# A change to a kernel

A Trainium2 kernel in raw Bass. Each change is traced through the code before it is run; then its result is given, and at the end why.

## The inputs

From the reference program:

~~~python
kernel_name = 'mk_metaformer_d2_conv_nchw128_r4_e8d652'
~~~

The reference program's inputs, by name, type and shape:

~~~text
x: float32 [8, 32, 64, 64]
L0_conv_w1_real: float32 [32, 32, 32, 32]
L0_conv_w1_imag: float32 [32, 32, 32, 32]
L0_conv_w2_real: float32 [32, 32, 32, 32]
L0_conv_w2_imag: float32 [32, 32, 32, 32]
L0_ffn_gate_w: float32 [16, 32]
L0_ffn_gate_b: float32 [16]
L0_ffn_weight1: float32 [16, 33, 128]
L0_ffn_weight2: float32 [16, 129, 32]
L1_conv_w_d: float32 [32, 32, 9]
L1_conv_b_d: float32 [32]
L1_conv_w_u: float32 [32, 32, 9]
L1_conv_b_u: float32 [32]
L1_conv_w_r: float32 [32, 32, 9]
L1_conv_b_r: float32 [32]
L1_conv_w_l: float32 [32, 32, 9]
L1_conv_b_l: float32 [32]
L1_ffn_gate_w: float32 [16, 32]
L1_ffn_gate_b: float32 [16]
L1_ffn_weight1: float32 [16, 33, 128]
L1_ffn_weight2: float32 [16, 129, 32]
~~~

## The kernel

This version passes the check below. Parts that the changes do not touch are left out, as marked.

~~~python
from contextlib import ExitStack
import numpy as np
import concourse.bass as bass
from concourse import mybir
B, C, H, W = 8, 32, 64, 64
P = 128
BL, BH = P // C, B * C // P
TOK = H * W
KY = W // 2
NE, NHID = 16, 128
Q = 4
HO = H // Q
TAPS = 9
NT = TOK // P
BANK = 512
NW = 4
WRUN = W // NW
KYC = 4
NCH = KY // KYC
X8 = H // 2 // Q
WCOLS = 2 * X8 * KYC * 2 * C
NF = BH * TOK
LN_C_EPS, LN_T_EPS = (1e-6, 1e-6), 1e-5
MASKED = -3.0e38
F32 = mybir.dt.float32
BF16 = mybir.dt.bfloat16
ALU = mybir.AluOpType
ACT = mybir.ActivationFunctionType
AX_X = mybir.AxisListType.X
def build_kernel(nc, x_in, dft, wspec, conv_w, conv_b, gate_w, gate_b, w1, w2, b2, own, out):
    with ExitStack() as ctx:
        def sb(name, shape, dt=F32):
            return ctx.enter_context(nc.sbuf_tensor(name, shape, dt))
        def sem(name):
            return ctx.enter_context(nc.semaphore(name))
        RA, RB, RCD = sb("RA", [P, NF]), sb("RB", [P, NF]), sb("RCD", [P, 2 * NF])
        RC, RD = RCD[:, 0:NF], RCD[:, NF:2 * NF]
        RE = sb("RE", [P, 3 * WCOLS])
        PS = ctx.enter_context(nc.psum_tensor("PS", [P, 8, BANK], F32))
        dft_sb = sb("dft_sb", [P, 6, P])
        centre, ident, fwd_w, fwd_h, inv_h, inv_w = (dft_sb[:, i, :] for i in range(6))
# ... lines 42 to 67 left out
        s_gp, s_gpc = sem("gate_projected"), sem("gate_copied")
        s_cen, s_sq, s_sum = sem("ln_centred"), sem("squared"), sem("summed")
        s_xc, s_sqp = sem("centred_copied"), sem("squared_pool")
        s_std, s_rec, s_nrm = sem("std_ready"), sem("rstd_ready"), sem("ln_normed")
        s_full, s_da, s_dd = sem("group_full"), sem("group_drained_act"), sem("group_drained_dve")
        s_f2, s_xba, s_xbd = sem("spectrum_full"), sem("xb_written_act"), sem("xb_written_dve")
        s_mix, s_ma, s_md = sem("mixed"), sem("mix_drained_act"), sem("mix_drained_dve")
        s_t0, s_t1 = sem("products_re_turned"), sem("products_im_turned")
        s_tmp, s_comb = sem("products_im_copied"), sem("products_combined")
        s_if1, s_res = sem("image_full"), sem("residual_added")
        s_pr, s_lg = sem("projected"), sem("logits_scaled")
        s_ld, s_pm = sem("logits_drained"), sem("top8_of_quarter")
        s_mx, s_nm, s_rep = sem("top8_found"), sem("negmax_ready"), sem("top8_replaced")
        s_exp, s_rs, s_msk = sem("exps_ready"), sem("rsum_ready"), sem("weights_masked")
        s_ord = sem("weights_ordered")
        s_wt, s_wtd = sem("weights_turned"), sem("weights_scaled")
# ... lines 84 to 91 left out
        s_st, s_cv = sem("state_ready"), sem("conv_ready")
        s_row, s_arc = sem("row_fetched"), sem("row_archived")
        s_ph = [sem(f"columns_in{j}") for j in range(Q)]
        s_php = [sem(f"columns_in_pool{j}") for j in range(Q)]
        s_co = [sem(f"conv_out{i}") for i in range(NW)]
        s_cop = sem("conv_out_pool")
        s_x3, s_out = sem("conv_added"), sem("stored")
        N_SET, N_PAR = 6, 7
        def blk(region, n):
            return region[:, n * P:(n + 1) * P]
        def banks(b0, nb):
            return PS[:, b0:b0 + nb, :].rearrange("p k c -> p (k c)")
        XB = RB[:, :].rearrange("p (s x z r q b) -> p s x z r q b", s=2, x=X8, z=2 * KYC, r=2, q=Q)
        Z = RCD[:, :].rearrange("p (c x w n) -> p c x w n", c=NCH, x=X8, w=2)
        V = RA[:, :].rearrange("p (c x a r n) -> p c x a r n", c=NCH, x=X8, a=2, r=2)
        V_of_b = RA[:, :].rearrange("p (c m b) -> p c m b", c=NCH, b=B)
        WR = RE[:, :].rearrange("p (s a x y n) -> p s a x y n", s=3, a=2, x=X8, y=KYC)
        imtmp = RE[:, 0:2 * 1024].rearrange("p (s n) -> p s n", s=2)
        square = RE[:, 2 * WCOLS:3 * WCOLS].rearrange("p (s n) -> p s n", s=2)
        LT = RD[:, 0:TOK].rearrange("p (t h n) -> p t h n", h=BH, t=NT)
        L = (RB[:, 0:TOK], RC[:, 0:TOK])
        L2, E = RD[:, 0:TOK], RD[:, TOK:2 * TOK]
        WTOK = RE[:, 0:WCOLS].rearrange("p (t n) -> p t n", t=NT)
        XW = RD.rearrange("p (i b o v) -> p i b o v", i=Q, b=B, o=HO)
        XV = RE[:, 0:NF].rearrange("p (j b o v) -> p j b o v", j=Q, b=B, o=HO)
        XF = RB[:, :].rearrange("p (v j b o) -> p (v j) b o", v=HO, j=Q, b=B)
        CO = RD.rearrange("p (k i w t o) -> p k i w t o", k=NW, i=Q, w=WRUN, t=BH)
        X3 = RA[:, :].rearrange("p (k t i w o) -> p k t i w o", k=NW, t=BH, i=Q, w=WRUN)
        rowb = RE[:, NF:NF + 4 * P].rearrange("p (s b v) -> p s b v", s=4, b=B)
        def by_run(ap, k):
            return ap.rearrange("p (o i w) -> p i w o", o=HO, i=Q)[:, :, W - WRUN * (k + 1):W - WRUN * k, :]
        G_T1, G_T2, G_IF2, G_T3 = 0, 8, 16, 24
        G_LT = (32, 36)
        LN0, EX0 = (0, 16), (8, 24)
        LNS, EXS = (0, 12), (8, 20)
        def slot(j):
            return banks(2 * (j % 4), 2)
        def wait_drained(eng, j):
            eng.wait_ge(s_da, j // 2 + 1)
            if j >= 1:
                eng.wait_ge(s_dd, (j + 1) // 2)
        def wait_one_drained(eng, j):
            eng.wait_ge(s_dd if j % 2 else s_da, j // 2 + 1)
        def f1_pairs(g, i):
            o = RC.rearrange("p (t k r h) -> p t h r k", t=BH, k=KY, r=2)[:, g // 4, 16 * (g % 4):16 * (g % 4) + 16]
            return [(o, i.rearrange("p (h r k) -> p h r k", r=2, k=KY))]
        def t1_pairs(j):
            g = j - G_T1
            return [(RA[:, 1024 * g:1024 * g + 1024], slot(j))]
        def xb_pairs(c, bh):
            pairs = []
            for bl in range(BL):
                for q in range(Q):
                    i = PS[C * bl:C * bl + C, 2 * (c % 2) + bh, :].rearrange("p (z q r x) -> p q z r x", q=Q, r=2, x=X8)
                    o = XB[C * q:C * q + C, c % 2, :, :, :, q, bh * BL + bl].rearrange("p x z r -> p z r x")
                    pairs.append((o, i[:, q]))
            return pairs
        def z_bank(c, k):
            return RCD[:, 2048 * c + BANK * k:2048 * c + BANK * (k + 1)]
        def t2_pairs(j):
            c = j - G_T2
            pairs = []
            for bh in range(BH):
                o = RB[:, :].rearrange("p (t k b o) -> p t b k o", t=BH, k=KY, b=BL)[:, bh, :, KYC * c:KYC * c + KYC]
                i = slot(j)[:, BANK * bh:BANK * (bh + 1)].rearrange("p (b y o) -> p b y o", b=BL, y=KYC)
                pairs.append((o, i))
            return pairs
        def if2_pairs(j):
            g = j - G_IF2
            o = RA[:, :].rearrange("p (t h r k) -> p t k r h", t=BH, h=H, r=2)[:, g // 4, 8 * (g % 4):8 * (g % 4) + 8]
            return [(o, slot(j).rearrange("p (k r h) -> p k r h", k=8, r=2))]
        def t3_pairs(j):
            g = j - G_T3
            return [(RB[:, 1024 * g:1024 * g + 1024], slot(j))]
        def xw_pairs(g, i):
            i = i.rearrange("p (b o i v) -> p i b o v", b=BL, o=4, i=Q)
            return [(XW[:, k, :, 4 * (g % 4):4 * (g % 4) + 4, :].rearrange("p (b t) o v -> p t b o v", t=BH)[:, g // 4],
                     i[:, k]) for k in range(Q)]
        def ln_slot(g):
            return banks(2 * (g % 4), 2)
        def lt_pair(l, j):
            g = j - G_LT[l]
            if l == 0:
                return L[0][:, 1024 * g:1024 * g + 1024], slot(j)
            return by_run(L[1], g), slot(j).rearrange("p (i w o) -> p i w o", i=Q, w=WRUN)
        def part(x, l, g):
            if l == 0:
                return x[:, 1024 * g:1024 * g + 1024]
            return x.rearrange("p (h w) -> p h w", w=W)[:, :, W - WRUN * (g + 1):W - WRUN * g]
        CW = (E, RC[:, TOK:2 * TOK])
        def centred(l, g):
            return RB[:, 1024 * (7 - g):1024 * (8 - g)] if l else RA[:, 1024 * g:1024 * g + 1024]
        def row_count(s, t):
            return 127 * (s // 2) + 63 * (s % 2) + t + 1
        def row_at(image, s, q, u):
            if s % 2:
                q, u = HO - 1 - q, Q - 1 - u
            if image is XF:
                return XF[:, bass.ds(Q * q + u, 1)].rearrange("p a b o -> p (a b) o")
            qs = bass.ds(q, 1)
            if image is XW:
                return XW[:, u, :, qs, :].rearrange("p b o v -> p b (o v)")
            return XV[:, u, :, :, qs].rearrange("p b o v -> p b (o v)")
        SRC, DST = (XW, XW, XV, XF), (XW, XW, XF, XF)
        MOVED = (5, 5, 4, 2)
        def on_pool(n, m):
            return m == 3 or (m == 2 and n % 2 == 0)
        def wait_columns(eng, j):
            share = sum(on_pool(j, i) for i in range(Q))
            eng.wait_ge(s_ph[j], 16 * (Q * len(MOVED) - share))
            eng.wait_ge(s_php[j], 16 * share)
        def move_rows(eng, n, mine, sems):
            o1 = HO - sum(MOVED[:n])
            o0 = o1 - MOVED[n]
            eng.wait_ge(s_arc, 63 + 63 - Q * o0)
            for j in range(Q):
                for i in range(Q):
                    if mine(j, i):
                        eng.dma_start(XV[C * i:C * i + C, j, :, o0:o1, :],
                                      XW[C * j:C * j + C, i, :, o0:o1, :]).then_inc(sems[j], 16)
        def move_columns(eng, v0, v1, mine, done):
            k = NW - 1 - v0 // (HO // NW)
            w0 = Q * v0 % WRUN
            eng.wait_ge(s_arc, 3 * 63 + 63 - Q * v0)
            for i in range(Q):
                for bl in range(BL):
                    if mine(i, bl):
                        eng.dma_start(CO[C * bl:C * bl + C, k, i, w0:w0 + Q * (v1 - v0)],
                                      XF[C * i:C * i + C, Q * v0:Q * v1, BH * bl:BH * bl + BH, :]
                                      ).then_inc(done, 16)
        block = ctx.enter_context(nc.Block())
        @block.sync
        def _(sp):
            for g in range(8):
                sp.dma_start(RA[:, 1024 * g:1024 * g + 1024], x_in[:, 1024 * g:1024 * g + 1024]).then_inc(s_x[g], 16)
            for c in range(2):
                sp.dma_start(RE[:, WCOLS * c:WCOLS * (c + 1)], wspec[c]).then_inc(s_wc[c], 16)
            for o, i in ((conv_sb, conv_w), (convb_sb, conv_b), (gate_sb, gate_w), (gateb_sb, gate_b),
                         (w2_sb, w2), (b2_sb, b2), (own_sb, own)):
                sp.dma_start(o[:], i).then_inc(s_par, 16)
            sp.dma_start(w1_sb[:], w1[0]).then_inc(s_w1[0], 16)
            for c in range(2, NCH):
                if c == 2:
                    sp.wait_ge(s_sum, 8)
                else:
                    sp.wait_ge(s_mix, 4 * (c - 2))
                sp.dma_start(RE[:, WCOLS * (c % 3):WCOLS * (c % 3 + 1)], wspec[c]).then_inc(s_wc[c % 3], 16)
            sp.wait_ge(s_t0, NCH)
            sp.wait_ge(s_t1, NCH)
            sp.dma_start(RC, x_in).then_inc(s_xr, 16)
            sp.wait_ge(s_h, 1)
            sp.dma_start(w1_sb[:], w1[1]).then_inc(s_w1[1], 16)
            for n in range(len(MOVED)):
                move_rows(sp, n, lambda j, i: n < len(MOVED) - 1 or not on_pool(j, i), s_ph)
            for k in range(3):
                move_columns(sp, 12 - 4 * k, 16 - 4 * k, lambda i, bl: True, s_co[k])
            move_columns(sp, 2, 4, lambda i, bl: True, s_co[3])
            move_columns(sp, 0, 2, lambda i, bl: not on_pool(i, bl), s_co[3])
            for i in range(NW):
                sp.wait_ge(s_ad, 16 + 4 * (i + 1))
                sp.dma_start(out[:, 2048 * i:2048 * i + 2048], RA[:, 2048 * i:2048 * i + 2048]).then_inc(s_out, 16)
            sp.wait_ge(s_out, 16 * NW)
        @block.gpsimd
        def _(pool):
            pool.memset(RB[:, :], 0.0).then_inc(s_zero, 1)
            def squares(l):
                for g in range(1, 8, 2):
                    pool.wait_ge(s_xc, 8 * l + g + 1)
                    pool.wait_ge(s_sum, EX0[l] + g - 1)
                    xc = centred(l, g)
                    pool.tensor_tensor(square[:, 1, 0:1024], xc, xc, ALU.mult).then_inc(s_sqp, 1)
            squares(0)
            move_rows(pool, len(MOVED) - 1, on_pool, s_php)
            for k in range(NW):
                if k == NW - 1:
                    share = sum(on_pool(i, bl) for i in range(Q) for bl in range(BL))
                    move_columns(pool, 0, 2, on_pool, s_cop)
                    pool.wait_ge(s_cop, 16 * share)
                    pool.wait_ge(s_co[k], 16 * (2 * Q * BL - share))
                else:
                    pool.wait_ge(s_co[k], 16 * Q * BL)
                for bh in range(BH):
                    pool.tensor_tensor(X3[:, k, bh], CO[:, k, :, :, bh],
                                       by_run(RC[:, TOK * bh:TOK * (bh + 1)], k), ALU.add).then_inc(s_x3, 1)
            squares(1)
        @block.tensor
        def _(pe):
            def group(j, ins, rhs):
                for n, lhs in enumerate(ins):
                    if rhs is None:
                        m = pe.transpose(blk(slot(j), n), lhs, ident)
                    else:
                        m = pe.matmul(blk(slot(j), n), lhs, rhs, start=True, stop=True)
                m.then_inc(s_full, 1)
            def norm_tokens(ln, src, follow):
                def centre_group(g):
                    if ln == 0:
                        pe.wait_ge(s_x[g], 16)
                    else:
                        pe.wait_ge(s_ad, min(14 + g, 16))
                    if g >= 4:
                        pe.wait_ge(s_fd, 8 * ln + g - 3)
                    for n in range(8):
                        m = pe.matmul(blk(ln_slot(g), n), src(g, n), centre, start=True, stop=True)
                    m.then_inc(s_cen, 1)
# ... lines 297 to 303 left out
            def keep_warm(bank, n):
                for _ in range(n):
                    pe.matmul(PS[:, bank, 0:P], warm[:, :], warm[:, :], start=True, stop=True)
# ... lines 307 to 309 left out
            def dft_w(g):
                for n in range(8):
                    m = pe.matmul(blk(ln_slot(g), n), blk(RD, 8 * g + n), fwd_w, start=True, stop=True)
                return m
            norm_tokens(0, lambda g, n: blk(RA, 8 * g + n), dft_w)
            for g in range(8):
                if g < 4:
                    pe.wait_ge(s_fd, 8)
                else:
                    wait_one_drained(pe, G_T1 + g - 4)
                group(G_T1 + g, [blk(RC, 8 * g + n) for n in range(8)], None)
            def spectrum(c):
                if c == 0:
                    wait_drained(pe, G_T1 + 7)
                if c >= 2:
                    pe.wait_ge(s_xbd, c - 1)
                    pe.wait_ge(s_xba, c - 1)
                for bh in range(BH):
                    for y in range(KYC):
                        m = pe.matmul(blk(PS[:, 2 * (c % 2) + bh, :], y), blk(RA, bh * KY + c * KYC + y), fwd_h,
                                      start=True, stop=True)
                m.then_inc(s_f2, 1)
            def mix(c):
# ... lines 333 to 335 left out
                for k in range(4):
                    if c >= 1:
                        pe.wait_ge(s_md if k < 2 else s_ma, 2 * (c - 1) + k % 2 + 1)
                    for n in range(8):
                        x, y = divmod(8 * k + n, KYC)
# ... lines 341 to 351 left out
            for c in range(NCH):
                if c == 0:
                    pe.wait_ge(s_xbd, NCH)
                    pe.wait_ge(s_xba, NCH)
                pe.wait_ge(s_md, 2 * NCH if c else 2)
                pe.wait_ge(s_ma, 2 * NCH if c else 2)
                if c >= 2:
                    pe.wait_ge(s_comb, c - 1)
                    pe.wait_ge(s_tmp, c - 1)
                for w, s in ((0, s_t0), (1, s_t1)):
                    for x in range(X8):
                        m = pe.transpose(blk(banks(4 * (c % 2) + 2 * w, 2), x), Z[:, c, x, w], ident)
                    m.then_inc(s, 1)
            pe.wait_ge(s_comb, NCH)
            pe.wait_ge(s_tmp, NCH)
            for c in range(NCH):
                if c >= 4:
                    wait_one_drained(pe, G_T2 + c - 4)
                group(G_T2 + c, [V_of_b[:, c, :, b] for b in range(B)], None)
            for g in range(8):
                wait_drained(pe, G_T2 + 2 * (g % 4) + 1)
                wait_one_drained(pe, G_IF2 + g - 4)
                group(G_IF2 + g, [blk(RB, 8 * g + n) for n in range(8)], inv_h)
            for g in range(8):
                wait_drained(pe, G_IF2 + (3 if g < 4 else 7))
                wait_one_drained(pe, G_T3 + g - 4)
                group(G_T3 + g, [blk(RA, 8 * g + n) for n in range(8)], None)
            for g in range(8):
                wait_drained(pe, G_T3 + min(g + 4, 7))
                if g >= 4:
                    pe.wait_ge(s_res, g - 3)
                for n in range(8):
                    m = pe.matmul(blk(banks(2 * (g % 4), 2), n), blk(RB, 8 * g + n), inv_w, start=True, stop=True)
                m.then_inc(s_if1, 1)
            pe.wait_ge(s_res, 8)
            pe.wait_ge(s_par, 16 * N_PAR)
            for l in range(2):
                m = pe.matmul(PS[:, l, 0:BL * NE], centre, gate_sb[:, l, :], start=True, stop=True)
            m.then_inc(s_gp, 1)
            def experts(l):
                pe.wait_ge(s_gpc, 3)
                if l == 1:
                    pe.wait_ge(s_st, row_count(3, H - 1))
                for g in range(8):
                    if l == 1:
                        pe.wait_ge(s_x3, 2 * (g // 2) + 2)
                    if g >= 2:
                        pe.wait_ge(s_xc, 8 * l + g - 1)
                    for n in range(8):
                        t, bh = 8 * (g // 2) + n, g % 2
                        src = blk(RC, bh * NT + t) if l == 0 else blk(RA, 8 * g + n)
                        m = pe.matmul(PS[:, 4 * (g % 2) + n // 2, 192 * (n % 2):192 * (n % 2) + 192], src,
                                      proj[:, l, :], start=True, stop=True)
                    m.then_inc(s_pr, 1)
                for g in range(4):
                    pe.wait_ge(s_lg, 8 * l + 2 * g + 2)
                    if g % 2 == 0:
                        pe.wait_ge(s_xc, 8 * l + 7 + g // 2)
                    group(G_LT[l] + g, [LT[:, 8 * g + n].rearrange("p h n -> p (h n)") for n in range(8)], None)
                pe.wait_ge(s_ld, 4 * l + 4)
                keep_warm(0, 110)
                pe.wait_ge(s_rs, l + 1)
                pe.transpose(PS[0:1, 6, 0:P], rsum[:, :], ident).then_inc(s_rt, 1)
                def pool_tokens(g):
                    pe.wait_ge(s_wtd, 4 * l + g + 1)
                    for t in range(8 * g, 8 * g + 8):
                        for bh in range(BH):
                            m = pe.matmul(PS[:, 4 + bh, 0:P], blk(centred(l, 2 * (t // 8) + bh), t % 8), WTOK[:, t, :],
                                          start=(t == 0), stop=(t == NT - 1))
                    return m
                for g in range(4):
                    pe.wait_ge(s_ord if l else s_msk, g + 1)
                    if g >= 2:
                        pe.wait_ge(s_wtd, 4 * l + g - 1)
# ... lines 426 to 428 left out
                    if g == 1:
                        pe.wait_ge(s_rr, l + 1)
                        pe.matmul(PS[0:C, 7, 0:P], ones[:, :], rs_row[:, :], start=True, stop=True).then_inc(s_rb, 1)
                    if g >= 1:
                        pool_tokens(g - 1)
# ... lines 434 to 447 left out
                pe.transpose(PS[:, 4, 0:C], eout[:, :, :].rearrange("p b e -> p (b e)"),
                             ident[0:C, 0:C]).then_inc(s_ot, 1)
                keep_warm(3, 10)
                pe.wait_ge(s_os, l + 1)
                for k in range(16):
# ... lines 453 to 459 left out
                    pe.matmul(PS[:, 4 + k % 4, :], espread[:, BL * bh:BL * bh + BL, :].rearrange("p b o -> p (b o)"), rhs,
                              start=True, stop=True).then_inc(s_sc, 1)
            experts(0)
            def turn_rows(g):
                for n in range(8):
                    bl, hb = divmod(n, 2)
                    m = pe.transpose(blk(ln_slot(g), n), blk(RA, 8 * g + BL * hb + bl), ident)
                return m
# ... lines 468 to 471 left out
                def step(q, u):
                    pe.wait_ge(s_st, row_count(s, Q * q + u - 1))
                    for d in range(3):
                        m = pe.matmul(PS[:, u % 2, 0:P].rearrange("p (b v) -> p b v", b=B), conv_sb[:, s, d, :],
                                      state[:, (u + 1 + s) % 2, :, d:d + HO], start=(d == 0), stop=(d == 2))
                    m.then_inc(s_cv, 1)
                    for _ in range(4):
                        pe.matmul(PS[:, 2, 0:P], warm[:, :], warm[:, :], start=True, stop=True)
# ... lines 480 to 486 left out
        def _(act):
            act.dma_start(dft_sb[:], dft).then_inc(s_dft, 16)
            def root(n, first, width, eps):
                act.wait_ge(s_sum, n + 1)
                act.activation(std[:, first:first + width], sums[:, first:first + width], ACT.Sqrt, bias=eps,
                               scale=1.0 / C).then_inc(s_std, 1)
            def norm_tokens(ln, pairs):
                def drain_follower(g):
                    act.wait_ge(s_ff, 8 * ln + g + 1)
                    for o, i in pairs(g, ln_slot(g)):
                        m = act.copy(o, i)
                    m.then_inc(s_fd, 1)
                for g in range(8):
                    if g >= 4:
                        drain_follower(g - 4)
                    act.wait_ge(s_cen, 8 * ln + g + 1)
                    if LN0[ln] + g >= 2:
                        act.wait_ge(s_sum, LN0[ln] + g - 1)
                    act.activation(square[:, g % 2, 0:1024], ln_slot(g), ACT.Square).then_inc(s_sq, 1)
                    if g >= 1:
                        root(LN0[ln] + g - 1, 32 * (g - 1), 32, eps_sb[:, 0:1])
                root(LN0[ln] + 7, 224, 32, eps_sb[:, 0:1])
                for g in range(4, 8):
                    drain_follower(g)
            def drain(j, pairs):
                act.wait_ge(s_full, j + 1)
                for o, i in pairs(j):
                    m = act.copy(o, i)
                m.then_inc(s_da, 1)
            act.wait_ge(s_set, N_SET)
            norm_tokens(0, f1_pairs)
            for j in range(G_T1, G_T1 + 8, 2):
                drain(j, t1_pairs)
            def spread(c):
                act.wait_ge(s_f2, c + 1)
                if c == 0:
                    act.wait_ge(s_zero, 1)
                if c >= 2:
                    act.wait_ge(s_mix, 4 * (c - 1))
                for o, i in xb_pairs(c, 1):
                    m = act.copy(o, i)
                m.then_inc(s_xba, 1)
            spread(0)
            for c in range(NCH):
                if c + 1 < NCH:
                    spread(c + 1)
                for k in (2, 3):
                    act.wait_ge(s_mix, 4 * c + k + 1)
                    act.copy(z_bank(c, k), PS[:, 4 + k, :]).then_inc(s_ma, 1)
            for c in range(NCH):
                act.wait_ge(s_t1, c + 1)
                if c >= 2:
                    act.wait_ge(s_comb, c - 1)
                act.copy(imtmp[:, c % 2, :], banks(4 * (c % 2) + 2, 2)).then_inc(s_tmp, 1)
            for j in range(G_T2, G_T2 + 8, 2):
                drain(j, t2_pairs)
            for j in range(G_IF2, G_IF2 + 8, 2):
                drain(j, if2_pairs)
            for j in range(G_T3, G_T3 + 8, 2):
                drain(j, t3_pairs)
            def experts(l):
                for g in range(8):
                    act.wait_ge(s_pr, 8 * l + g + 1)
                    xc = PS[:, 4 * (g % 2):4 * (g % 2) + 4, 0:384].rearrange("p k (j n) -> p k j n", j=2)[:, :, :, 0:P]
                    t0, bh = 8 * (g // 2), g % 2
                    raw = PS[:, 4 * (g % 2):4 * (g % 2) + 4, 0:384].rearrange("p k (j n) -> p k j n", j=2)[:, :, :, P:]
                    act.copy(LT[:, t0:t0 + 8, bh, :].rearrange("p (k j) n -> p k j n", j=2), raw)
                    if g % 2 == 0:
                        act.wait_ge(s_sum, EX0[l] + g - 1)
                        act.activation(square[:, 0, 0:1024].rearrange("p (k j n) -> p k j n", k=4, j=2), xc,
                                       ACT.Square).then_inc(s_sq, 1)
                    act.copy(centred(l, g).rearrange("p (k j n) -> p k j n", k=4, j=2), xc).then_inc(s_xc, 1)
                    if g >= 1:
                        root(EX0[l] + g - 1, 32 * (g - 1), 32, eps_sb[:, 1:2])
                root(EX0[l] + 7, 224, 32, eps_sb[:, 1:2])
                for j in range(G_LT[l], G_LT[l] + 4):
                    act.wait_ge(s_full, j + 1)
                    o, i = lt_pair(l, j)
                    act.activation(o, i, ACT.Identity, bias=gateb_sb[:, l:l + 1]).then_inc(s_ld, 1)
                act.wait_ge(s_nm, l + 1)
                act.activation(E, L[l], ACT.Exp, bias=negmax[:, :], accum_out=expsum[:, :]).then_inc(s_exp, 1)
                if l == 1:
                    for k in range(NW):
                        act.wait_ge(s_msk, 4 + k + 1)
                        act.copy(CW[1][:, 1024 * k:1024 * k + 1024].rearrange("p (i w o) -> p i w o", i=Q, w=WRUN),
                                 by_run(E, k)).then_inc(s_ord, 1)
                act.wait_ge(s_rt, l + 1)
                act.copy(rs_row[:, :], PS[0:1, 6, 0:P]).then_inc(s_rr, 1)
                act.wait_ge(s_rb, l + 1)
                act.copy(rs_rep[:, :], PS[0:C, 7, 0:P]).then_inc(s_rp, 1)
                act.wait_ge(s_h, l + 1)
                act.activation(hid[:, :, :].rearrange("p e b -> p (e b)"), PS[:, 6, 0:P], ACT.Gelu).then_inc(s_g, 1)
# ... lines 579 to 581 left out
            for s in range(4):
                def fetch(s, q, u):
                    act.activation(rowb[:, u], row_at(SRC[s], s, q, u), ACT.Identity,
                                   bias=convb_sb[:, s:s + 1]).then_inc(s_row, 1)
                def archive(q, u):
                    act.copy(row_at(DST[s], s, q, u), state[:, (u + s) % 2, :, 1:1 + HO]).then_inc(s_arc, 1)
                def step(q, u):
                    act.wait_ge(s_st, row_count(s, Q * q + u))
                    fetch(s, q + (u + 1) // Q, (u + 1) % Q)
                    archive(q, u)
# ... lines 592 to 615 left out
        def _(dve):
# ... lines 617 to 622 left out
            def norm_tokens(ln):
                def total(g):
                    dve.wait_ge(s_sq, LNS[ln] + g + 1)
                    dve.tensor_reduce(sums[:, 32 * g:32 * g + 32],
                                      square[:, g % 2, 0:1024].rearrange("p (a c) -> p a c", c=C), AX_X,
                                      ALU.add).then_inc(s_sum, 1)
                total(0)
                for g in range(8):
# ... lines 631 to 648 left out
                    m.then_inc(s_nrm, 1)
            def drain(j, pairs):
                dve.wait_ge(s_full, j + 1)
                for o, i in pairs(j):
                    m = dve.tensor_copy(o, i)
                m.then_inc(s_dd, 1)
# ... lines 655 to 657 left out
            def spread(c):
                dve.wait_ge(s_f2, c + 1)
                if c == 0:
                    dve.wait_ge(s_zero, 1)
                if c >= 2:
                    dve.wait_ge(s_mix, 4 * (c - 1))
                for o, i in xb_pairs(c, 0):
                    m = dve.tensor_copy(o, i)
                m.then_inc(s_xbd, 1)
            spread(0)
            for c in range(NCH):
                if c + 1 < NCH:
                    spread(c + 1)
                for k in (0, 1):
                    dve.wait_ge(s_mix, 4 * c + k + 1)
                    dve.tensor_copy(z_bank(c, k), PS[:, 4 + k, :]).then_inc(s_md, 1)
            for c in range(NCH):
                dve.wait_ge(s_t0, c + 1)
                dve.wait_ge(s_tmp, c + 1)
                by_re = banks(4 * (c % 2), 2).rearrange("p (x a r n) -> p x a r n", x=X8, a=2, r=2)
                by_im = imtmp[:, c % 2, :].rearrange("p (x a r n) -> p x a r n", x=X8, a=2, r=2)
                dve.tensor_tensor(V[:, c, :, :, 0, :], by_re[:, :, :, 0, :], by_im[:, :, :, 1, :], ALU.subtract)
                dve.tensor_tensor(V[:, c, :, :, 1, :], by_re[:, :, :, 1, :], by_im[:, :, :, 0, :],
                                  ALU.add).then_inc(s_comb, 1)
            for j in range(G_T2 + 1, G_T2 + 8, 2):
                drain(j, t2_pairs)
            for j in range(G_IF2 + 1, G_IF2 + 8, 2):
                drain(j, if2_pairs)
            for j in range(G_T3 + 1, G_T3 + 8, 2):
                drain(j, t3_pairs)
            dve.wait_ge(s_xr, 16)
            for g in range(8):
                dve.wait_ge(s_if1, g + 1)
                x1 = RC[:, 1024 * g:1024 * g + 1024]
                dve.tensor_tensor(x1, banks(2 * (g % 4), 2), x1, ALU.add).then_inc(s_res, 1)
            dve.wait_ge(s_par, 16 * N_PAR)
            dve.tensor_scalar(negb_sb[:, :], convb_sb[:, :], -1.0, None, ALU.mult).then_inc(s_gpc, 1)
            dve.tensor_copy(proj[:, :, 0:P], centre.unsqueeze(1).to_broadcast([P, 2, P])).then_inc(s_gpc, 1)
            dve.wait_ge(s_gp, 1)
            dve.tensor_copy(proj[:, :, P:], PS[:, 0:2, 0:BL * NE]).then_inc(s_gpc, 1)
            def experts(l):
                def total(g):
                    if g % 2:
                        dve.wait_ge(s_sqp, 4 * l + g // 2 + 1)
                    else:
                        dve.wait_ge(s_sq, EXS[l] + g // 2 + 1)
                    dve.tensor_reduce(sums[:, 32 * g:32 * g + 32],
                                      square[:, g % 2, 0:1024].rearrange("p (a c) -> p a c", c=C), AX_X,
                                      ALU.add).then_inc(s_sum, 1)
                def scale(g):
                    t0, bh = 8 * (g // 2), g % 2
                    r = rstd[:, :].rearrange("p (t h b) -> p h t b", h=BH, b=BL)[:, bh, t0:t0 + 8, :]
                    dve.wait_ge(s_std, EX0[l] + g + 1)
                    dve.reciprocal(r, std[:, 32 * g:32 * g + 32].rearrange("p (t b) -> p t b", b=BL)
                                   ).then_inc(s_rec, 1)
                    dve.wait_ge(s_rec, EX0[l] + g + 1)
                    lt = LT[:, t0:t0 + 8, bh, :].rearrange("p t (b e) -> p t b e", e=NE)
                    dve.tensor_tensor(lt, lt, r.unsqueeze(3).to_broadcast([P, 8, BL, NE]), ALU.mult).then_inc(s_lg, 1)
                total(0)
                for g in range(8):
                    if g < 7:
                        total(g + 1)
                    scale(g)
                for g in range(4):
                    dve.wait_ge(s_ld, 4 * l + g + 1)
                    dve.max(cand[:, 8 * g:8 * g + 8], part(L[l], l, g)).then_inc(s_pm, 1)
                dve.wait_ge(s_pm, 4 * l + 4)
                dve.max(top8[:, :], cand[:, :]).then_inc(s_mx, 1)
                dve.wait_ge(s_mx, l + 1)
                dve.tensor_scalar(negmax[:, :], top8[:, 0:1], -1.0, None, ALU.mult).then_inc(s_nm, 1)
                dve.match_replace(L2, top8[:, :], L[l], MASKED).then_inc(s_rep, 1)
                dve.wait_ge(s_exp, l + 1)
# ... lines 730 to 749 left out
                dve.tensor_tensor(eout[:, :, :].rearrange("p b e -> p e b"),
                                  PS[0:C, 7, 0:P].rearrange("p (e b) -> p e b", b=B),
                                  b2_sb[:, l, :].unsqueeze(2).to_broadcast([C, NE, B]), ALU.add).then_inc(s_ob, 1)
                dve.wait_ge(s_ot, l + 1)
                dve.scalar_tensor_tensor(out=espread[:, :, :],
# ... lines 755 to 757 left out
                for k in range(16):
                    dve.wait_ge(s_sc, 16 * l + k + 1)
                    if l == 0:
                        x2 = RC[:, BANK * k:BANK * (k + 1)]
                        dve.tensor_tensor(x2, PS[:, 4 + k % 4, :], x2, ALU.add).then_inc(s_ad, 1)
                    else:
                        run, half, bh = k // 4, k // 2 % 2, k % 2
                        x4 = RA[:, 2048 * run + 1024 * bh + BANK * half:2048 * run + 1024 * bh + BANK * (half + 1)]
                        dve.tensor_tensor(x4, PS[:, 4 + k % 4, :], x4, ALU.add).then_inc(s_ad, 1)
            experts(0)
            norm_tokens(1)
            for s in range(4):
# ... lines 770 to 775 left out
                def step(q, u):
                    dve.wait_ge(s_cv, 63 * s + Q * q + u)
                    dve.wait_ge(s_row, 63 * s + Q * q + u)
                    dve.scalar_tensor_tensor(out=state[:, (u + s) % 2, :, 1:1 + HO],
                                             in0=PS[:, u % 2, 0:P].rearrange("p (b v) -> p b v", b=B),
                                             scalar=negb_sb[:, s:s + 1], in1=rowb[:, u],
                                             op0=ALU.max, op1=ALU.add).then_inc(s_st, 1)
                for u in range(1, Q):
                    step(0, u)
# ... lines 785 to 801 left out
    inv_h = inv.transpose(3, 0, 1, 2).reshape(2, Q, X8, 2, 2, H)
    inv_h = inv_h.transpose(2, 0, 3, 1, 4, 5).reshape(P, P)
    a = 2 * np.pi * np.outer(ky, w) / W
    twice = np.where(ky == 0, 1.0, 2.0)[:, None]
    inv_w = np.kron(np.eye(2), np.concatenate([twice * np.cos(a), -twice * np.sin(a)], 0))
    return np.ascontiguousarray(np.stack([centre, np.eye(P), fwd_w, fwd_h, inv_h, inv_w], 1).astype(np.float32))
def banded(w):
    m = np.zeros((Q, C, 3, Q, C), w.dtype)
    for d in range(3):
        for i in range(Q):
            for j in range(Q):
                k = Q * (d - 1) + i - j + TAPS // 2
                if 0 <= k < TAPS:
                    m[i, :, d, j, :] = w[:, :, k].T
    return m.reshape(P, 3, P)
def kernel(**inputs):
# ... lines 818 to 824 left out
    conv_b = np.stack([np.tile(a[f"L1_conv_b_{s}"], Q) for s in "durl"], 1)
# ... lines 826 to 829 left out
    gate_b = np.stack([np.tile(a[f"L{l}_ffn_gate_b"], B) for l in range(2)], 1)
# ... lines 831 to 838 left out
    args = [nc.dram_tensor(k, v.shape, F32, kind="ExternalInput").ap() for k, v in arrays.items()]
    args.append(nc.dram_tensor("out", (P, NF), F32, kind="ExternalOutput").ap())
# ... lines 841 to 846 left out
~~~

## The check

Each version is built for the chip and then run in the instruction-level simulator with its race detector on. The run must end, and the outputs must be finite and agree with the reference within bounds. A version can fail by a data race, a semaphore race, a deadlock, NaN or inf, wrong values, a read of memory that it has not written, or a refusal by the build. The simulator fills memory that was never written with NaN and refuses most reads of bytes that still belong to an earlier tile.

## Change 1, to the kernel above

~~~diff
--- before.py
+++ after.py
@@ -74,6 +74,8 @@
         s_mix, s_ma, s_md = sem("mixed"), sem("mix_drained_act"), sem("mix_drained_dve")
         s_t0, s_t1 = sem("products_re_turned"), sem("products_im_turned")
         s_tmp, s_comb = sem("products_im_copied"), sem("products_combined")
+        s_tf, s_td = sem("turned_full"), sem("turned_drained")
+        s_df, s_dr = sem("dft_h_full"), sem("dft_h_drained")
         s_if1, s_res = sem("image_full"), sem("residual_added")
         s_pr, s_lg = sem("projected"), sem("logits_scaled")
         s_ld, s_pm = sem("logits_drained"), sem("top8_of_quarter")
@@ -95,7 +97,7 @@
         s_php = [sem(f"columns_in_pool{j}") for j in range(Q)]
         s_co = [sem(f"conv_out{i}") for i in range(NW)]
         s_cop = sem("conv_out_pool")
-        s_x3, s_out = sem("conv_added"), sem("stored")
+        s_x3, s_x3d, s_out = sem("conv_added_pool"), sem("conv_added_dve"), sem("stored")
         N_SET, N_PAR = 6, 7
         def blk(region, n):
             return region[:, n * P:(n + 1) * P]
@@ -120,10 +122,11 @@
         rowb = RE[:, NF:NF + 4 * P].rearrange("p (s b v) -> p s b v", s=4, b=B)
         def by_run(ap, k):
             return ap.rearrange("p (o i w) -> p i w o", o=HO, i=Q)[:, :, W - WRUN * (k + 1):W - WRUN * k, :]
-        G_T1, G_T2, G_IF2, G_T3 = 0, 8, 16, 24
-        G_LT = (32, 36)
+        G_T1 = 0
+        G_LT = (8, 12)
         LN0, EX0 = (0, 16), (8, 24)
-        LNS, EXS = (0, 12), (8, 20)
+        POOL_GROUPS = (1, 3, 5)
+        LNS, EXS = (0, 13), (8, 21)
         def slot(j):
             return banks(2 * (j % 4), 2)
         def wait_drained(eng, j):
@@ -132,6 +135,10 @@
                 eng.wait_ge(s_dd, (j + 1) // 2)
         def wait_one_drained(eng, j):
             eng.wait_ge(s_dd if j % 2 else s_da, j // 2 + 1)
+        def turn_slot(g):
+            return banks(2 * (g % 2), 2)
+        def dft_slot(g):
+            return banks(4 + 2 * (g % 2), 2)
         def f1_pairs(g, i):
             o = RC.rearrange("p (t k r h) -> p t h r k", t=BH, k=KY, r=2)[:, g // 4, 16 * (g % 4):16 * (g % 4) + 16]
             return [(o, i.rearrange("p (h r k) -> p h r k", r=2, k=KY))]
@@ -148,21 +155,18 @@
             return pairs
         def z_bank(c, k):
             return RCD[:, 2048 * c + BANK * k:2048 * c + BANK * (k + 1)]
-        def t2_pairs(j):
-            c = j - G_T2
+        def t2_pairs(c):
             pairs = []
             for bh in range(BH):
                 o = RB[:, :].rearrange("p (t k b o) -> p t b k o", t=BH, k=KY, b=BL)[:, bh, :, KYC * c:KYC * c + KYC]
-                i = slot(j)[:, BANK * bh:BANK * (bh + 1)].rearrange("p (b y o) -> p b y o", b=BL, y=KYC)
+                i = turn_slot(c)[:, BANK * bh:BANK * (bh + 1)].rearrange("p (b y o) -> p b y o", b=BL, y=KYC)
                 pairs.append((o, i))
             return pairs
-        def if2_pairs(j):
-            g = j - G_IF2
-            o = RA[:, :].rearrange("p (t h r k) -> p t k r h", t=BH, h=H, r=2)[:, g // 4, 8 * (g % 4):8 * (g % 4) + 8]
-            return [(o, slot(j).rearrange("p (k r h) -> p k r h", k=8, r=2))]
-        def t3_pairs(j):
-            g = j - G_T3
-            return [(RB[:, 1024 * g:1024 * g + 1024], slot(j))]
+        def if2_pairs(g):
+            o = RD.rearrange("p (t h r k) -> p t k r h", t=BH, h=H, r=2)[:, g % 2, 8 * (g // 2):8 * (g // 2) + 8]
+            return [(o, dft_slot(g).rearrange("p (k r h) -> p k r h", k=8, r=2))]
+        def t3_pairs(g):
+            return [(RB[:, 1024 * g:1024 * g + 1024], turn_slot(g))]
         def xw_pairs(g, i):
             i = i.rearrange("p (b o i v) -> p i b o v", b=BL, o=4, i=Q)
             return [(XW[:, k, :, 4 * (g % 4):4 * (g % 4) + 4, :].rearrange("p (b t) o v -> p t b o v", t=BH)[:, g // 4],
@@ -219,6 +223,9 @@
                         eng.dma_start(CO[C * bl:C * bl + C, k, i, w0:w0 + Q * (v1 - v0)],
                                       XF[C * i:C * i + C, Q * v0:Q * v1, BH * bl:BH * bl + BH, :]
                                       ).then_inc(done, 16)
+        def add_conv(eng, k, bh, done):
+            eng.tensor_tensor(X3[:, k, bh], CO[:, k, :, :, bh], by_run(RC[:, TOK * bh:TOK * (bh + 1)], k),
+                              ALU.add).then_inc(done, 1)
         block = ctx.enter_context(nc.Block())
         @block.sync
         def _(sp):
@@ -255,24 +262,18 @@
         def _(pool):
             pool.memset(RB[:, :], 0.0).then_inc(s_zero, 1)
             def squares(l):
-                for g in range(1, 8, 2):
+                for g in POOL_GROUPS:
                     pool.wait_ge(s_xc, 8 * l + g + 1)
                     pool.wait_ge(s_sum, EX0[l] + g - 1)
                     xc = centred(l, g)
                     pool.tensor_tensor(square[:, 1, 0:1024], xc, xc, ALU.mult).then_inc(s_sqp, 1)
             squares(0)
             move_rows(pool, len(MOVED) - 1, on_pool, s_php)
-            for k in range(NW):
-                if k == NW - 1:
-                    share = sum(on_pool(i, bl) for i in range(Q) for bl in range(BL))
-                    move_columns(pool, 0, 2, on_pool, s_cop)
-                    pool.wait_ge(s_cop, 16 * share)
-                    pool.wait_ge(s_co[k], 16 * (2 * Q * BL - share))
-                else:
-                    pool.wait_ge(s_co[k], 16 * Q * BL)
+            for k in range(NW - 1):
+                pool.wait_ge(s_co[k], 16 * Q * BL)
                 for bh in range(BH):
-                    pool.tensor_tensor(X3[:, k, bh], CO[:, k, :, :, bh],
-                                       by_run(RC[:, TOK * bh:TOK * (bh + 1)], k), ALU.add).then_inc(s_x3, 1)
+                    add_conv(pool, k, bh, s_x3)
+            move_columns(pool, 0, 2, on_pool, s_cop)
             squares(1)
         @block.tensor
         def _(pe):
@@ -364,25 +365,51 @@
                     m.then_inc(s, 1)
             pe.wait_ge(s_comb, NCH)
             pe.wait_ge(s_tmp, NCH)
-            for c in range(NCH):
-                if c >= 4:
-                    wait_one_drained(pe, G_T2 + c - 4)
-                group(G_T2 + c, [V_of_b[:, c, :, b] for b in range(B)], None)
+            def turn(g, ins):
+                for n, lhs in enumerate(ins):
+                    m = pe.transpose(blk(turn_slot(g), n), lhs, ident)
+                m.then_inc(s_tf, 1)
+            def turn_spectrum(c):
+                if c >= 2:
+                    pe.wait_ge(s_td, c - 1)
+                turn(c, [V_of_b[:, c, :, b] for b in range(B)])
+            def dft_h(g):
+                pe.wait_ge(s_td, 2 * (g // 2) + 2)
+                if g >= 2:
+                    pe.wait_ge(s_dr, g - 1)
+                for n in range(8):
+                    m = pe.matmul(blk(dft_slot(g), n), blk(RB, KY * (g % 2) + 8 * (g // 2) + n), inv_h,
+                                  start=True, stop=True)
+                m.then_inc(s_df, 1)
+            for c in range(4):
+                turn_spectrum(c)
             for g in range(8):
-                wait_drained(pe, G_T2 + 2 * (g % 4) + 1)
-                wait_one_drained(pe, G_IF2 + g - 4)
-                group(G_IF2 + g, [blk(RB, 8 * g + n) for n in range(8)], inv_h)
+                dft_h(g)
+                if g % 2 and g < 5:
+                    turn_spectrum(g + 3)
+                    turn_spectrum(g + 4)
+            def turn_image(g):
+                if g == 0:
+                    pe.wait_ge(s_dr, 7)
+                if g == 4:
+                    pe.wait_ge(s_dr, 8)
+                pe.wait_ge(s_td, 8 + max(g - 1, 0))
+                turn(g, [blk(RD, 8 * g + n) for n in range(8)])
+            def dft_w_back(g):
+                pe.wait_ge(s_td, 8 + g + 1)
+                if g < 2:
+                    pe.wait_ge(s_dr, 7 + g)
+                else:
+                    pe.wait_ge(s_res, g - 1)
+                for n in range(8):
+                    m = pe.matmul(blk(dft_slot(g), n), blk(RB, 8 * g + n), inv_w, start=True, stop=True)
+                m.then_inc(s_if1, 1)
+            turn_image(0)
+            turn_image(1)
             for g in range(8):
-                wait_drained(pe, G_IF2 + (3 if g < 4 else 7))
-                wait_one_drained(pe, G_T3 + g - 4)
-                group(G_T3 + g, [blk(RA, 8 * g + n) for n in range(8)], None)
-            for g in range(8):
-                wait_drained(pe, G_T3 + min(g + 4, 7))
-                if g >= 4:
-                    pe.wait_ge(s_res, g - 3)
-                for n in range(8):
-                    m = pe.matmul(blk(banks(2 * (g % 4), 2), n), blk(RB, 8 * g + n), inv_w, start=True, stop=True)
-                m.then_inc(s_if1, 1)
+                dft_w_back(g)
+                if g + 2 < 8:
+                    turn_image(g + 2)
             pe.wait_ge(s_res, 8)
             pe.wait_ge(s_par, 16 * N_PAR)
             for l in range(2):
@@ -394,7 +421,10 @@
                     pe.wait_ge(s_st, row_count(3, H - 1))
                 for g in range(8):
                     if l == 1:
-                        pe.wait_ge(s_x3, 2 * (g // 2) + 2)
+                        if g < 6:
+                            pe.wait_ge(s_x3, 2 * (g // 2) + 2)
+                        else:
+                            pe.wait_ge(s_x3d, 2)
                     if g >= 2:
                         pe.wait_ge(s_xc, 8 * l + g - 1)
                     for n in range(8):
@@ -497,8 +527,10 @@
                         m = act.copy(o, i)
                     m.then_inc(s_fd, 1)
                 for g in range(8):
+                    if g == 4:
+                        drain_follower(0)
                     if g >= 4:
-                        drain_follower(g - 4)
+                        drain_follower(g - 3)
                     act.wait_ge(s_cen, 8 * ln + g + 1)
                     if LN0[ln] + g >= 2:
                         act.wait_ge(s_sum, LN0[ln] + g - 1)
@@ -506,7 +538,7 @@
                     if g >= 1:
                         root(LN0[ln] + g - 1, 32 * (g - 1), 32, eps_sb[:, 0:1])
                 root(LN0[ln] + 7, 224, 32, eps_sb[:, 0:1])
-                for g in range(4, 8):
+                for g in range(5, 8):
                     drain_follower(g)
             def drain(j, pairs):
                 act.wait_ge(s_full, j + 1)
@@ -538,12 +570,12 @@
                 if c >= 2:
                     act.wait_ge(s_comb, c - 1)
                 act.copy(imtmp[:, c % 2, :], banks(4 * (c % 2) + 2, 2)).then_inc(s_tmp, 1)
-            for j in range(G_T2, G_T2 + 8, 2):
-                drain(j, t2_pairs)
-            for j in range(G_IF2, G_IF2 + 8, 2):
-                drain(j, if2_pairs)
-            for j in range(G_T3, G_T3 + 8, 2):
-                drain(j, t3_pairs)
+            for first, pairs in ((0, t2_pairs), (8, t3_pairs)):
+                for g in range(8):
+                    act.wait_ge(s_tf, first + g + 1)
+                    for o, i in pairs(g):
+                        m = act.copy(o, i)
+                    m.then_inc(s_td, 1)
             def experts(l):
                 for g in range(8):
                     act.wait_ge(s_pr, 8 * l + g + 1)
@@ -551,9 +583,9 @@
                     t0, bh = 8 * (g // 2), g % 2
                     raw = PS[:, 4 * (g % 2):4 * (g % 2) + 4, 0:384].rearrange("p k (j n) -> p k j n", j=2)[:, :, :, P:]
                     act.copy(LT[:, t0:t0 + 8, bh, :].rearrange("p (k j) n -> p k j n", j=2), raw)
-                    if g % 2 == 0:
+                    if g not in POOL_GROUPS:
                         act.wait_ge(s_sum, EX0[l] + g - 1)
-                        act.activation(square[:, 0, 0:1024].rearrange("p (k j n) -> p k j n", k=4, j=2), xc,
+                        act.activation(square[:, g % 2, 0:1024].rearrange("p (k j n) -> p k j n", k=4, j=2), xc,
                                        ACT.Square).then_inc(s_sq, 1)
                     act.copy(centred(l, g).rearrange("p (k j n) -> p k j n", k=4, j=2), xc).then_inc(s_xc, 1)
                     if g >= 1:
@@ -679,17 +711,16 @@
                 dve.tensor_tensor(V[:, c, :, :, 0, :], by_re[:, :, :, 0, :], by_im[:, :, :, 1, :], ALU.subtract)
                 dve.tensor_tensor(V[:, c, :, :, 1, :], by_re[:, :, :, 1, :], by_im[:, :, :, 0, :],
                                   ALU.add).then_inc(s_comb, 1)
-            for j in range(G_T2 + 1, G_T2 + 8, 2):
-                drain(j, t2_pairs)
-            for j in range(G_IF2 + 1, G_IF2 + 8, 2):
-                drain(j, if2_pairs)
-            for j in range(G_T3 + 1, G_T3 + 8, 2):
-                drain(j, t3_pairs)
+            for g in range(8):
+                dve.wait_ge(s_df, g + 1)
+                for o, i in if2_pairs(g):
+                    m = dve.tensor_copy(o, i)
+                m.then_inc(s_dr, 1)
             dve.wait_ge(s_xr, 16)
             for g in range(8):
                 dve.wait_ge(s_if1, g + 1)
                 x1 = RC[:, 1024 * g:1024 * g + 1024]
-                dve.tensor_tensor(x1, banks(2 * (g % 4), 2), x1, ALU.add).then_inc(s_res, 1)
+                dve.tensor_tensor(x1, dft_slot(g), x1, ALU.add).then_inc(s_res, 1)
             dve.wait_ge(s_par, 16 * N_PAR)
             dve.tensor_scalar(negb_sb[:, :], convb_sb[:, :], -1.0, None, ALU.mult).then_inc(s_gpc, 1)
             dve.tensor_copy(proj[:, :, 0:P], centre.unsqueeze(1).to_broadcast([P, 2, P])).then_inc(s_gpc, 1)
@@ -697,10 +728,10 @@
             dve.tensor_copy(proj[:, :, P:], PS[:, 0:2, 0:BL * NE]).then_inc(s_gpc, 1)
             def experts(l):
                 def total(g):
-                    if g % 2:
-                        dve.wait_ge(s_sqp, 4 * l + g // 2 + 1)
+                    if g in POOL_GROUPS:
+                        dve.wait_ge(s_sqp, 3 * l + g // 2 + 1)
                     else:
-                        dve.wait_ge(s_sq, EXS[l] + g // 2 + 1)
+                        dve.wait_ge(s_sq, EXS[l] + (g + 1) // 2 + 1)
                     dve.tensor_reduce(sums[:, 32 * g:32 * g + 32],
                                       square[:, g % 2, 0:1024].rearrange("p (a c) -> p a c", c=C), AX_X,
                                       ALU.add).then_inc(s_sum, 1)
@@ -718,6 +749,12 @@
                     if g < 7:
                         total(g + 1)
                     scale(g)
+                    if l == 1 and g == 3:
+                        share = sum(on_pool(i, bl) for i in range(Q) for bl in range(BL))
+                        dve.wait_ge(s_cop, 16 * share)
+                        dve.wait_ge(s_co[NW - 1], 16 * (2 * Q * BL - share))
+                        for bh in range(BH):
+                            add_conv(dve, NW - 1, bh, s_x3d)
                 for g in range(4):
                     dve.wait_ge(s_ld, 4 * l + g + 1)
                     dve.max(cand[:, 8 * g:8 * g + 8], part(L[l], l, g)).then_inc(s_pm, 1)
~~~

### Trace

1. Hunks in order.
 - New semaphores s_tf/s_td (turned), s_df/s_dr (dft_h), s_x3d.
 - G_LT becomes (8, 12). POOL_GROUPS is (1, 3, 5). LNS/EXS become (0, 13), (8, 21).
 - turn_slot uses banks 0-3 and dft_slot banks 4-7.
 - t2_pairs and t3_pairs read turn_slot. if2_pairs reads dft_slot and writes RD instead of RA.
 - add_conv helper. Pool squares drop group 7. Pool adds only k=0..2, then issues its column DMAs without waiting.
 - PE: turn_spectrum, dft_h, turn_image and dft_w_back are interleaved. Groups 6 and 7 of experts(1) wait on s_x3d.
 - ACT: follower drains run one group earlier, all t2/t3 drains move here, and it squares group 7.
 - DVE: all if2 drains, residual from dft_slot, new sq/sqp counts, and the k=3 conv add after scale(3).
 - Partly left out: dft_tables, experts, kernel, mix, norm_tokens. Those lines are not guessed at.

2. s_full counts. The remaining groups are T1 (8), LT0 (4) and LT1 (4). ACT waits `s_full, j + 1` with j=8..11, then 12..15: values 9..12 and 13..16. slot(8) is banks 0-1, as slot(32) was. s_da/s_dd are now raised only by T1, and the visible waits name only G_T1. Closed.

3. Spectrum turns. Do banks 0-7 still hold products? PE first waits `s_comb, NCH` and `s_tmp, NCH`, so both readers have finished. turn_spectrum(0) and (1) are free; c=2 waits s_td 1, c=3 waits 2, c=7 waits 6. Each is the drain of c-2. The t2 drain writes RB over XB, whose last readers are PE mix matmuls. ACT waits s_tf, and the Trainium skill's tensor engine page says matmuls start and complete in program order, so those reads are over.

4. dft_h operands. RB is (t k b o) with 128-wide blocks at 32t+k. Turn c writes k=4c..4c+3 for both t. dft_h(g) reads blocks 32(g%2)+8(g//2)+n, needing c=2(g//2) and the next: s_td 2, 2, 4, 4, 6, 6, 8, 8. Could PE wait for a turn it has not issued?
 - Turns 0..3 precede dft_h(0) and (1).
 - After g=1, turns 4,5 are issued (s_td 3, 4).
 - After g=3, turns 6,7 (s_td 5, 6).
 - g=5 adds none, and g=6 needs 8, all issued.
 No cycle. Bank reuse for g>=2 waits s_dr g-1, the drain of g-2.

5. RD as the image. if2_pairs(g) writes t=g%2, k=8(g//2)..+7 over all h and r, matching the blocks read. RD held Z for c=4..7; its readers are the product transposes, earlier on PE than the matmul that raises s_df. RC is loaded by DMA, but that is the other half of RCD. Does turn_image see every k? For t=0 it needs g=0,2,4,6, hence `s_dr, 7`; at g=4 it waits 8. Complete. Later LT writes into RD follow s_pr, after turn_image on PE.

6. turn_image and dft_w_back.
 - turn_image(0), (1) wait s_td 8; g=2 waits 9; g=7 waits 14. Each frees the slot of g-2.
 - t3 drain g overwrites RB[1024g..]. All dft_h reads precede turn_image(0) on PE, so s_tf 9 orders them.
 - dft_w_back(g) waits s_td 9+g. g=0 waits s_dr 7 (dft_h(6) drained), g=1 waits 8, g=2 waits s_res 1, g=7 waits s_res 6.
 - Order is turn 0, 1, back 0, turn 2, back 1 and so on. back 0 needs s_td 9, which turn 0 permits. No cycle.
 - At the end s_td 16 and s_res 8 have been seen, so all eight banks are free for the gate and expert projections.
 PE, ACT and DVE never share a bank unordered: each slot passes by semaphore.

7. Earlier follower drains. Can ACT block before Square(4)? It drains 0, releasing centre_group(4) through s_fd 1, then 1. follow(1) must precede centre_group(5), which itself needs s_fd 2, so PE reaches it. Its normalisation needs std of group 1, whose root ran at g=2. At g=7 drain 4 needs follow(4); root(4) ran at g=5, and centre_group(7) needs s_fd 4, supplied at g=6. DVE's norm lines are partly left out, but the visible look-ahead is not shown beyond the squares already made. If total(g+1) is the look-ahead, total(5) suffices for group 4, and Square(5) and Square(6) are both issued by then. Closed on printed lines, with that small residue.

8. Square accounting. ACT squares groups 0,2,4,6,7: five, so s_sq runs 8, 13, 21, 26. `(g + 1) // 2 + 1` gives 1,2,3,4,5. Pool: `3 * l + g // 2 + 1` gives 1,2,3 then 4,5,6. Does ACT's group 7 write square slot 1 under Pool's group 5? It waits s_sum EX0+6, meaning total(5) is done. total(5) itself follows scale(4), whose root(4) ran at ACT's g=5. total(6) precedes scale(5), and root(6) at g=7 needs total(6): no cycle. LN1's first squares wait s_sum 15 and 16, covering both slots.

9. Conv add on DVE, deadlock. PE groups 0..5 need s_x3 2,2,4,4,6,6, and Pool gives exactly 6. Group 6 needs s_x3d 2. DVE reaches the add after total(4) and scale(3). total(4) needs ACT square 4, and scale(3) needs root(3), run at ACT's g=4. None needs group 6. The add's other waits are s_cop and s_co[3], fed by DMAs issued before Pool's squares(1) and by SP, the last of them gated by s_arc 252 from the finished recurrence. Pool's g=5 needs s_sum 28, which total(3) already gives. Closed.

10. Conv add, memory.
 - CO k=3 is RD[6144:8192]. LT is RD[0:4096]; E (RD[4096:8192]) is written only after s_nm, later on DVE than the add.
 - RC run 3 spans both RC halves. ACT writes L[1] (RC) after s_full of LT1, issued after PE group 6 waited on s_x3d 2. The E reorder into RC is later still.
 - The pending DMAs read XF rows 0..15, RB[0:2048]. centred(1,6) and (1,7) write exactly that. ACT does so after s_pr of group 6, behind s_x3d, behind both DMA counts. Groups 4,5 write RB[2048:4096], run k=2, covered by s_x3 6.
 - X3 k=3 is RA[6144:8192]; old PE readers precede s_ff, s_fd and the rows that lead to s_arc.
 The counts are full: 16*share and 16*(32... that is 2*4*4)-share), as the removed Pool waits had, and full counts mean data landed. The Trainium skill's DMA page states that only the full increment does.

11. Legality. add_conv on VectorE uses SBUF operands with three free dimensions, as the logits scaling does; all start at partition 0, so the different-quadrant hang does not apply. DVE reading PSUM and writing fp32 SBUF is legal in if2. Pool touches no PSUM.

12. Weighing. No fault was met. The riskiest new access is DVE reading CO k=3 and XF being overwritten while column DMAs may be in flight. It is closed by `dve.wait_ge(s_cop, 16 * share)`, the s_co wait beside it and `pe.wait_ge(s_x3d, 2)`. The residue is the hidden norm_tokens order under the earlier drains. The forecast is a pass.

Verdict before the run: it passes the check (chance of passing: 88 in 100).

### Result

The version passed the check.

## Why change 1 passed

A near version failed with a data race:

~~~text
RaceCondition: Single-core race (core 0)
WRITE(RA) without proper synchronization with prior op READ(RA) which is PE instruction #969, but this WRITE is only synchronized with PE instructions through #968.
Prior Instruction I-1384 :  PE Matmult wait:S[turned_drained]>=3 out=[dt.float32@PS_set:[[4096, 128], [1, 128]]] in=[dt.float32@dft_sb_set+128:[[768, 128], [1, 128]], dt.float32@RA_set+4096:[[8192, 128], [8, 128]]] start_tensor_calc=True stop_tensor_calc=True is_transpose=True tile_size=(128, 128) tile_position=(0, 0) 
[cut]
~~~

From that version to this one:

~~~diff
--- before.py
+++ after.py
@@ -164,5 +164,5 @@
             return pairs
         def if2_pairs(g):
-            o = RA[:, :].rearrange("p (t h r k) -> p t k r h", t=BH, h=H, r=2)[:, g % 2, 8 * (g // 2):8 * (g // 2) + 8]
+            o = RD.rearrange("p (t h r k) -> p t k r h", t=BH, h=H, r=2)[:, g % 2, 8 * (g // 2):8 * (g // 2) + 8]
             return [(o, dft_slot(g).rearrange("p (k r h) -> p k r h", k=8, r=2))]
         def t3_pairs(g):
@@ -395,5 +395,5 @@
                     pe.wait_ge(s_dr, 8)
                 pe.wait_ge(s_td, 8 + max(g - 1, 0))
-                turn(g, [blk(RA, 8 * g + n) for n in range(8)])
+                turn(g, [blk(RD, 8 * g + n) for n in range(8)])
             def dft_w_back(g):
                 pe.wait_ge(s_td, 8 + g + 1)
~~~

The easiest place to break was the destination of the DFT drains. `V` lives in RA, and PE issues `turn_spectrum(4)` to `turn_spectrum(7)` only after `dft_h(1)` and `dft_h(3)`. The drains start after `dft_h(0)`, so their output must avoid the part of RA that those turns still have to read. The line `o = RD.rearrange("p (t h r k) -> p t k r h"...` does this. RD held only `Z`, whose transposes stand earlier on PE than the matmuls behind `s_df`.

The near version wrote that image to RA. Its message names a transpose with `wait:S[turned_drained]>=3` reading `RA_set+4096` at step 8. That is `turn_spectrum(4)`, b=0: it waits c-1=3 and starts at 4·1024. The unordered write is likely the DVE drain g=1. It waits `s_df` 2, which fits order through #968, just before #969, and it writes t=1, inside RA[4096:8192]. Drain 0 writes RA[0:4096], read by turns 0..3, already ahead of `dft_h(0)`.

The old kernel was safe in RA because all eight spectrum turns preceded the first inverse matmul on PE.

The rule is the message's: a write must be synchronised with the prior read. The overlap comes from the code.

The trace in hindsight. The forecast was right. Step 5 decided it: RD's former content `Z` is dead before `s_df` rises. It did not say that `V` in RA is still read by turns 4..7, which is why RD is needed, and step 12 named the conv add as the riskiest access instead.

Step 8 is false in "total(5) itself follows scale(4)": the DVE loop at g=4 runs `total(g + 1)`, then `scale(g)`, so total(5) precedes scale(4) and follows scale(3). The no-cycle finding stands.

Step 7 rested partly on left-out `norm_tokens` lines and an assumed look-ahead; the pass settles that doubt for the simulator. The chip was not run.

To carry over. When a change interleaves phases that used to run one after another, list for each drain's destination the source blocks still unread at its first trip, and check that the awaited semaphore comes after those reads or that the destination is a dead region.
